# A change to a kernel

A Trainium2 kernel in Tile. Each change is traced through the code before it is run; then its result is given, and at the end why.

## The inputs

From the reference program:

~~~python
kernel_name = 'mk_adaln_d1_jaxref_r4_9b2dc8'
~~~

The reference program's inputs, by name, type and shape:

~~~text
L0_attn_x: float32 [4, 512, 512]
L0_attn_ln1_g: float32 [512]
L0_attn_ln1_b: float32 [512]
L0_attn_ln2_g: float32 [512]
L0_attn_ln2_b: float32 [512]
L0_attn_tm_decay: float32 [512]
L0_attn_tm_first: float32 [512]
L0_attn_tm_mk: float32 [1, 1, 512]
L0_attn_tm_mv: float32 [1, 1, 512]
L0_attn_tm_mr: float32 [1, 1, 512]
L0_attn_Wk: float32 [512, 512]
L0_attn_Wv: float32 [512, 512]
L0_attn_Wr: float32 [512, 512]
L0_attn_Wo: float32 [512, 512]
L0_attn_cm_mk: float32 [1, 1, 512]
L0_attn_cm_mr: float32 [1, 1, 512]
L0_attn_Wkey: float32 [2048, 512]
L0_attn_Wval: float32 [512, 2048]
L0_attn_Wcr: float32 [512, 512]
L0_ffn_Wsh_up: float32 [2, 512, 256]
L0_ffn_Wsh_down: float32 [2, 256, 512]
L0_ffn_Wrt_up: float32 [16, 512, 256]
L0_ffn_Wrt_down: float32 [16, 256, 512]
L0_ffn_W_router: float32 [512, 16]
L0_c: float32 [4, 512]
L0_wmod: float32 [512, 3072]
~~~

## The kernel

This version passes the check below. Parts that the changes do not touch are left out, as marked.

~~~python
from contextlib import ExitStack
import concourse.bass as bass
import concourse.tile as tile
from concourse import mybir
from concourse.masks import make_identity
from concourse._compat import with_exitstack
F32 = mybir.dt.float32
I32 = mybir.dt.int32
AF = mybir.ActivationFunctionType
ALU = mybir.AluOpType
AX = mybir.AxisListType
P = 128
B, T, H = 4, 512, 512
NT = T // P
NK = H // P
FF = 4 * H
NF = FF // P
NG = FF // H
D = 256
ND = D // P
E_SH, E_RT = 2, 16
# ... lines 22 to 34 stand in the diff
(SA, CA, GA, SB, CB, GB) = range(6)
@with_exitstack
def adaln_block(
    ctx: ExitStack,
    tc: tile.TileContext,
    x: bass.AP,
    c_t: bass.AP,
    w_mod: bass.AP,
    vecs: bass.AP,
    wk_t: bass.AP,
    wv_t: bass.AP,
    wr_t: bass.AP,
    wo_t: bass.AP,
    wkey_t: bass.AP,
    wval_t: bass.AP,
    wcr_t: bass.AP,
    sh_up: bass.AP,
    sh_down: bass.AP,
    rt_up: bass.AP,
    rt_down: bass.AP,
    w_router: bass.AP,
    out: bass.AP,
):
    tc_guard = tc.manual_schedule(engines={getattr(mybir.EngineType, e) for e in ("PE", "DVE", "Activation", "Pool", "SP")})
    ctx.enter_context(tc_guard)
    nc = tc.nc
    SMALL = dict(allow_small_or_imprecise_dtypes=True)
    const = ctx.enter_context(tc.tile_pool(name="const", bufs=1))
    wpool = ctx.enter_context(tc.tile_pool(name="w", bufs=8))
    tpool = ctx.enter_context(tc.tile_pool(name="t", bufs=N_ROW_TILES))
    stat = ctx.enter_context(tc.tile_pool(name="stat", bufs=8))
    dram = ctx.enter_context(tc.tile_pool(name="dram", bufs=1, space=bass.MemoryType.DRAM))
# ... lines 67 to 73 stand in the diff
    def load_w(src, name, parts=1):
        w = w_tile(name)
        n = NK // parts
        rows = src.rearrange("(k p) o -> p k o", p=P)
        for i in range(parts):
            nc.sync.dma_start(w[:, i * n : (i + 1) * n, :], rows[:, i * n : (i + 1) * n, :])
        return w
    def load_mod(i, parts=1):
        return load_w(w_mod[:, i * H : (i + 1) * H], f"wmod_{i}", parts)
    def load_x(b, t, name):
        xt = row_tile(name)
        nc.sync.dma_start(xt, x[b, t * P : (t + 1) * P, :])
        return xt
    cs = const.tile([P, NK, B], F32, tag="cs", name="cs")
    nc.sync.dma_start(cs, c_t)
    vec = const.tile([P, 10, NK], F32, tag="vec", name="vec")
# ... lines 90 to 96 left out
    ident = const.tile([P, P], F32, tag="ident", name="ident")
    make_identity(nc, ident)
    minus_half = const.tile([P, 1], F32, tag="mhalf", name="minus_half")
    nc.gpsimd.memset(minus_half, -0.5)
    ones = const.tile([P, H], F32, tag="ones", name="ones")
    nc.gpsimd.memset(ones, 1.0)
    cs_wide = const.tile([P, NK, 32], F32, tag="cs_wide", name="cs_wide")
    nc.gpsimd.memset(cs_wide, 0.0)
    csig = const.tile([P, NK, B], F32, tag="csig", name="csig")
# ... lines 106 to 108 left out
    warm = bank("ps_warm", "acc")
    for i in range(N_WARM):
        nc.tensor.matmul(warm, ident, ones, start=(i == 0), stop=(i == N_WARM - 1))
    mod_d = dram.tile([6, B, H], F32, tag="mod", name="mod_d")
    def mod_products(rows):
        ps = bank(f"ps_mod_{rows[0]}", "acc")
        for k in range(NK):
            for j, i in enumerate(rows):
                nc.tensor.matmul(
# ... lines 118 to 122 left out
                    tile_position=(0, 32 * j),
                )
        return ps
    def mod_rows(rows, ps):
        row = row_tile(f"row_{rows[0]}")
        n_gates = sum(i in (GA, GB) for i in rows)
        if n_gates:
            at = slice(0, 32 * n_gates)
# ... lines 131 to 134 left out
        for j, i in enumerate(rows):
            at = slice(32 * j, 32 * j + B)
# ... lines 137 to 141 left out
    def spread(i, b):
        t = row_tile(f"mod_{i}_{b}")
        nc.sync.dma_start(t, mod_d[i, b : b + 1, :].broadcast_to([P, H]))
        return t
    def spread_first(i):
        ps = bank(f"ps_first_{i}", "ps")
# ... lines 148 to 176 left out
        nc.scalar.activation(n, src, AF.Identity, scale=rstd, bias=nm)
        return n
    def turned(xn, k, name, tag):
        ps = bank(f"ps_t_{name}_{k}", tag)
# ... lines 181 to 185 left out
        nc.scalar.activation(hT, ps, AF.Identity, scale=vec[:, gain, k : k + 1], bias=vec[:, bias, k : k + 1])
# ... lines 187 to 189 left out
        nc.scalar.activation(t, hT, AF.Copy, scale=vec[:, m, k : k + 1])
# ... lines 191 to 209 left out
    def mix_steps(xn, gain, bias, mixes, out, name, tag):
        ps = turned(xn, 0, name, tag)
        late = []
        yield
        for k in range(NK):
            ready, late = late, []
# ... lines 216 to 227 left out
    def time_front(b):
        xt = x1s[b]
# ... lines 230 to 254 left out
        yield from mix_steps(xn, LN1_G, LN1_B, (MK, MV, MR), time_mixes[b], f"ln1_{b}", "acc")
    def channel_front(b, tag):
        xt = x1s[b]
        s, xn = {}, {}
        for half in (0, 2, 4):
# ... lines 260 to 298 left out
        nc.scalar.activation(e2, ps_k, AF.Relu, scale=-1.0, bias=over[:, 1, m : m + 1])
        nc.scalar.activation(e1, ps_k, AF.Relu, bias=over[:, 0, m : m + 1])
        nc.scalar.activation(e2, e2, AF.Exp, scale=-1.0)
        nc.scalar.activation(e1, e1, AF.Exp, scale=-1.0)
        nc.scalar.activation(e1, e1, AF.Copy, scale=0.0)
# ... lines 304 to 312 left out
        nc.scalar.activation(er, ps_r, AF.Exp, scale=-1.0)
# ... lines 314 to 320 left out
        ps = bank(f"ps_k_{b}_{m}")
# ... lines 322 to 327 left out
        ps = bank(f"ps_v_{b}_{m}", tag)
# ... lines 329 to 334 left out
        ps = bank(f"ps_r_{b}_{m}")
# ... lines 336 to 346 left out
    def time_first():
        b = 0
        rws[b] = []
        xt = x1s[b]
# ... lines 351 to 392 left out
        rows = (GA, GB, CB, SB)
        ps = mod_products(rows)
# ... lines 395 to 415 left out
    def load_keys(b, p):
        lo = wpool.tile([P, 4, H], F32, tag="w", name=f"keys_{b}_{p}_lo")
        hi = wpool.tile([P, 4, H], F32, tag="w", name=f"keys_{b}_{p}_hi")
        blocks = [lo[:, i, :] for i in range(4)] + [hi[:, i, :] for i in range(3)]
        keys[b, p] = [t.rearrange("p (k f) -> p k f", k=NK // 2) for t in blocks]
        if b == 0:
            for i, f, h in ((A11, 0, 0), (A12, 0, 1), (S3, 1, 0), (A22, 1, 1)):
                at = f * (FF // 2) + p * HT
                rows = wkey_t[h * HT : (h + 1) * HT, at : at + HT]
# ... lines 425 to 436 left out
    def keep_keys(p):
        lo, hi = loaded.pop(p)
# ... lines 439 to 443 left out
    def load_quarter(b, q):
# ... lines 445 to 447 left out
        else:
            i, j = divmod(q, 2)
            rows = wval_t[i * (FF // 2) : (i + 1) * (FF // 2), j * HT : (j + 1) * HT]
            nc.sync.dma_start(w, rows.rearrange("(k p) o -> p k o", p=P))
        return w
    def value_sums():
        def load(n):
            t = [row_tile(f"wsum_{n}_{q}", (P, 2, HT)) for q in range(4)]
            for q in range(4):
                i, j = divmod(q, 2)
                at = i * (FF // 2) + n * 2 * P
                rows = wval_t[at : at + 2 * P, j * HT : (j + 1) * HT]
                nc.sync.dma_start(t[q], rows.rearrange("(k p) o -> p k o", p=P))
            return t
        def store(n, t):
            at = slice(n * 2 * HT, (n + 1) * 2 * HT)
# ... lines 464 to 481 left out
    def front_and_sums():
        sums = value_sums()
        next(sums)
        for i, _ in enumerate(channel_front(0, "acc")):
# ... lines 486 to 488 left out
        drain(gate_terms(0))
        yield
        drain(sums)
# ... lines 492 to 498 left out
    def channel_mix(b):
# ... lines 500 to 529 left out
        def gate(i, j, v, out):
            nc.scalar.activation(out, v, AF.Sigmoid)
            both = out.rearrange("p (t o) -> p t o", t=2)
            row = ga[:, None, j * HT : (j + 1) * HT].broadcast_to([P, 2, HT])
# ... lines 534 to 538 left out
        X = bank(f"ps_gx_{b}", "acc")
        gate_product(X, left["A11"], gate_block(0, 0), True)
        g1 = copied("g1", X)
# ... lines 542 to 597 left out
        for p in range(N_PAIR):
            k = keys.pop((b, p))
            X = bank(f"ps_kx_{b}_{p}", "acc")
# ... lines 601 to 633 left out
        def product(q, acts, ps, fresh, done=None, mid=None):
            w = quarters.pop((b, q))
            for half in range(2):
# ... lines 637 to 652 left out
                if done is not None:
# ... lines 654 to 657 left out
        def result(i, j, part):
            sr = srs[i, j]
            nc.vector.tensor_mul(sr, sr, part)
# ... lines 661 to 663 left out
        X = bank(f"ps_x_{b}", "acc")
        get(2)
        yield from product(Q11, a11, X, True, minus(a11, a21, a11), late)
        c1 = copied("c1", X)
        Y = bank(f"ps_y_{b}", "acc")
        get(3)
        yield from product(T2, a11, Y, True)
        u2 = row_tile(f"u2_{b}")
        nc.vector.tensor_add(u2, c1, Y)
        Z = bank(f"ps_z_{b}", "acc")
# ... lines 674 to 678 left out
        yield from product(Q21, a12, X, False, minus(a12, a12, a11))
        result(0, 0, X)
        get(6)
        yield from product(T3, a21, Y, False)
        nc.vector.tensor_add(c5, c5, Y)
        result(1, 1, c5)
        if b + 1 < B:
            load_keys(b + 1, 0)
            gas[b + 1] = spread(GA, b + 1)
        yield from product(Q22, a12, Z, False)
        nc.vector.tensor_add(u2, u2, Z)
        result(0, 1, u2)
        yield from product(T4, a22, Y, False)
# ... lines 692 to 710 stand in the diff
    def table(name, n=NT):
        return stat.tile([P, n, E_RT], F32, tag=name, name=name, bufs=1)
    def channel_back(b):
        last = b == B - 1
        cb, sb = spread(CB, b), spread(SB, b)
        xt = x1s[b]
        s, xn = {}, {}
        def pause(n):
            for _ in range(n if last else 0):
                yield
        def m(t):
            xn[t] = row_tile(f"h3r_{b}_{t}")
            modulated(xn[t], xt[t], s[t], cb, sb)
# ... lines 724 to 726 left out
        def chunk(k, ps):
            h = row_tile(f"h3_{b}_{k}", (P, T))
            if last and k % 2:
                nc.vector.tensor_copy(h, ps)
            else:
                nc.scalar.activation(h, ps, AF.Copy)
            h3s[b].append(h)
        for t in range(NT):
            s[t] = statistics(xt[t], f"ln3_{b}_{t}")
# ... lines 736 to 743 left out
        if not last:
            yield
        if last:
            pss = [bank(f"ps_t_ln3_{b}_{k}", "acc") for k in range(NK)]
            for t in range(NT):
                for k in range(NK):
                    nc.tensor.transpose(pss[k][:, t * P : (t + 1) * P], xn[t][:, k * P : (k + 1) * P], ident)
# ... lines 751 to 755 left out
        else:
            for half in (0, 2):
                pss = [turned(xn, k, f"ln3_{b}", "ps") for k in (half, half + 1)]
# ... lines 759 to 762 left out
        ps = bank(f"ps_l_{b}")
# ... lines 764 to 775 left out
        wide = [P, NT, E_RT]
        tiles = slice(b * NT, (b + 1) * NT)
        def widened(t):
            return t[:, :, None].broadcast_to(wide)
        def each(t):
            return t[:, None, :].broadcast_to(wide)
        logits = table("logits")
        nc.vector.tensor_reduce(
            logits,
            ps_l.rearrange("p (t k e) -> p t k e", t=NT, k=NK)[:, :, :, :E_RT].rearrange("p t k e -> p t e k"),
            AX.X,
            ALU.add,
        )
        red, total, probs = small("red", NT), small("total", NT), table("probs")
        nc.vector.tensor_reduce(red, logits, AX.X, ALU.max)
        nc.vector.tensor_tensor(probs, logits, widened(red), ALU.subtract)
        nc.scalar.activation(probs, probs, AF.Exp)
        yield
        nc.vector.tensor_reduce(total, probs, AX.X, ALU.add)
        nc.vector.reciprocal(total, total)
        nc.vector.tensor_tensor(probs, probs, widened(total), ALU.mult)
        for i in range(TOP):
            top, pick = gates[:, i, tiles], picks[i][:, tiles, :]
            nc.vector.tensor_reduce(top, probs, AX.X, ALU.max)
            nc.vector.tensor_tensor(pick, probs, widened(top), ALU.is_equal)
            nc.vector.tensor_tensor(pick, pick, each(order), ALU.mult)
            rank = small("rank", NT)
            nc.vector.tensor_reduce(rank, pick, AX.X, ALU.max)
            nc.vector.tensor_tensor(pick, pick, widened(rank), ALU.is_equal)
            if i == 0:
                nc.vector.scalar_tensor_tensor(probs, pick, -2.0, probs, ALU.mult, ALU.add)
        both = table("both")
        nc.vector.tensor_add(both, picks[0][:, tiles, :], picks[1][:, tiles, :])
        yield
        yield from pause(1)
        ps_n = bank(f"ps_n_{b}")
        W = NT * E_RT
        for j, mat in enumerate((ones[:, :P], ahead)):
            nc.tensor.matmul(ps_n[:, j * W : (j + 1) * W], mat, both.rearrange("p t e -> p (t e)"), start=True, stop=True)
        yield
# ... lines 816 to 866 stand in the diff
            for t in range(NT):
                n = b * NT + t
                nc.vector.tensor_scalar(
                    at_row[i][:, t, :], ramp, row_of[:, i, t : t + 1], number[:, n : n + 1], ALU.is_equal, ALU.mult
                )
# ... lines 872 to 897 stand in the diff
                        stop=(i == TOP - 1 and t == NT - 1),
# ... lines 899 to 945 stand in the diff
    def load_shared(e):
        wu, wd = expert_tile(f"wsh_{e}")
        nc.sync.dma_start(wu, sh_up[e].rearrange("(k p) d -> p k d", p=P))
        nc.sync.dma_start(wd, sh_down[e].rearrange("(k p) h -> p k h", p=P))
        return wu, wd
    def shared_up(b, halves=False):
        mids[b] = []
        for wu, _ in shared:
            for m in range(ND):
                ps = bank(f"ps_up_sh_{b}_{len(mids[b])}")
                for k in range(NK):
                    nc.tensor.matmul(
                        ps, wu[:, k, m * P : (m + 1) * P], h3s[b][k], start=(k == 0), stop=(k == NK - 1)
                    )
                    if halves and k % 2:
                        yield
                act = row_tile(f"mid_{b}_{len(mids[b])}", (P, T))
                nc.scalar.activation(act, ps, AF.Gelu)
                mids[b].append(act)
                if not halves:
                    yield
        h3s[b] = None
    def down_products(b, t, ps, js):
        for j in js:
            nc.tensor.matmul(
                ps,
                mids[b][j][:, t * P : (t + 1) * P],
                shared[j // ND][1][:, j % ND, :],
# ... lines 974 to 976 left out
    def scaled_onto(b, t, part):
        add = row_tile(f"add_{b}_{t}")
        nc.vector.tensor_mul(add, part, gbs[b])
        nc.vector.tensor_add(x1s[b][t], x1s[b][t], add)
    def down_bank(b, t):
        return bank(f"ps_down_sh_{b}_{t}", "acc")
    def shared_down(b, halves=False):
        for t in range(NT):
            ps = down_bank(b, t)
            if halves:
                down_products(b, t, ps, (0, 1))
                yield
                down_products(b, t, ps, (2, 3))
                yield
            else:
                down_products(b, t, ps, range(4))
# ... lines 993 to 1015 stand in the diff
            nc.tensor.transpose(ps[:, k * P : (k + 1) * P], xg[:, k * P : (k + 1) * P], ident)
        xt = row_tile(f"xt_{s}", (P, NK, P))
        nc.vector.tensor_copy(xt.rearrange("p k t -> p (k t)"), ps)
        return s, xt, wu, wd
    def up(s, xt, wu, wd):
        ps = bank(f"ps_up_{s}")
        for k in range(NK):
            nc.tensor.matmul(ps[:, :D], xt[:, k, :], wu[:, k, :], start=(k == 0), stop=(k == NK - 1))
        act = row_tile(f"act_{s}", (P, D))
        nc.scalar.activation(act, ps[:, :D], AF.Gelu)
        return s, act, wd
    def turn_mid(s, act, wd):
        ps = bank(f"ps_at_{s}", "acc")
        for j in range(ND):
            nc.tensor.transpose(ps[:, j * P : (j + 1) * P], act[:, j * P : (j + 1) * P], ident)
        at = row_tile(f"at_{s}", (P, ND, P))
        nc.vector.tensor_copy(at.rearrange("p k t -> p (k t)"), ps[:, : ND * P])
        return s, at, wd
    def down(s, at, wd):
        ps = bank(f"ps_down_{s}", "acc")
        for j in range(ND):
            nc.tensor.matmul(ps, at[:, j, :], wd[:, j, :], start=(j == 0), stop=(j == ND - 1))
# ... lines 1038 to 1057 stand in the diff
        got[b, t] = []
        for c in range(TOP):
            y = row_tile(f"y_{c}_{n}")
# ... lines 1061 to 1080 stand in the diff
        nc.sync.dma_start(out[b, t * P : (t + 1) * P, :], x1s[b][t])
    def weave(main, back, plan=()):
        plan = iter(plan)
        for _ in main:
            for _ in range(next(plan, 1)):
                next(back, None)
    def drain(back):
        for _ in back:
            pass
    def chained(*parts):
        for p in parts:
            yield from p()
    inv = const.tile([P, 5, NK], F32, tag="inv", name="inv")
    nc.vector.tensor_scalar(inv, vec[:, MK : CR + 1, :], -1.0, 1.0, ALU.mult, ALU.add)
    over = const.tile([P, 2, NK], F32, tag="over", name="over")
    nc.vector.tensor_scalar(over[:, 0, :], vec[:, FIRST, :], -NEG, None, ALU.add)
    nc.vector.tensor_scalar(over[:, 1, :], vec[:, FIRST, :], -1.0, NEG, ALU.mult, ALU.add)
    first = time_first()
    next(first)
    order = const.tile([P, E_RT], F32, tag="order", name="order")
    nc.gpsimd.iota(order, pattern=[[-1, E_RT]], base=E_RT, channel_multiplier=0, **SMALL)
    ramp = const.tile([P, P], F32, tag="ramp", name="ramp")
    nc.gpsimd.iota(ramp, pattern=[[1, P]], base=0, channel_multiplier=0, **SMALL)
# ... lines 1104 to 1111 stand in the diff
    )
    square = [P, E_RT, E_RT]
    upto = const.tile(square, F32, tag="upto", name="upto")
    nc.gpsimd.affine_select(
        upto,
        ones[:, 0:1, None].broadcast_to(square),
        pattern=[[1, E_RT], [-1, E_RT]],
        base=0,
        channel_multiplier=0,
        compare_op=ALU.is_ge,
        fill=0.0,
    )
    router = const.tile([P, NK, 32], F32, tag="router", name="router")
    nc.gpsimd.memset(router, 0.0)
    back = time_front(1)
    for _ in range(4):
        next(back)
    weave(first, back, (1, 1, 1, 1, 0, 0, 0))
    drain(back)
    for b in range(1, B):
        if b + 1 < B:
            back = chained(lambda: time_front(b + 1))
        else:
# ... lines 1135 to 1137 left out
            gas[0] = spread(GA, 0)
        weave(time_mix(b), back, (2, 2, 1, 2) if b == 1 else ())
        drain(back)
    nc.sync.dma_start(router[:, :, :E_RT], w_router.rearrange("(k p) e -> p k e", p=P))
    for b in range(B):
        parts = []
        if b + 1 < B:
            parts.append(lambda: channel_front(b + 1, "ps"))
        if b >= 1:
            parts.append(lambda: channel_back(b - 1))
        if b + 1 < B:
            parts.append(lambda: gate_terms(b + 1))
        back = chained(*parts)
# ... lines 1151 to 1204 stand in the diff
        for j in range(4):
            nc.tensor.matmul(
                ps[:, :HT],
                mids[B - 1][j][:, (NT - 1) * P :],
                shared[j // ND][1][:, j % ND, at],
                start=(j == 0),
                stop=(j == 3),
            )
        add = row_tile(f"add_last_{at.start}", (P, HT))
        nc.vector.tensor_mul(add, ps[:, :HT], gbs[B - 1][:, at])
        nc.vector.tensor_add(last[:, at], last[:, at], add)
        nc.sync.dma_start(out[B - 1, (NT - 1) * P :, at], last[:, at])
_VECS = ["ln1_g", "ln1_b", "ln2_g", "ln2_b", "tm_first", "tm_mk", "tm_mv", "tm_mr", "cm_mk", "cm_mr"]
def kernel(**inputs):
# ... lines 1219 to 1225 left out
    laid = {
# ... lines 1227 to 1230 left out
        "wk_t": a["L0_attn_Wk"].T,
        "wv_t": a["L0_attn_Wv"].T,
        "wr_t": a["L0_attn_Wr"].T,
        "wo_t": a["L0_attn_Wo"].T,
        "wkey_t": a["L0_attn_Wkey"].T,
        "wval_t": a["L0_attn_Wval"].T,
        "wcr_t": a["L0_attn_Wcr"].T,
        "sh_up": a["L0_ffn_Wsh_up"],
        "sh_down": a["L0_ffn_Wsh_down"],
        "rt_up": a["L0_ffn_Wrt_up"],
        "rt_down": a["L0_ffn_Wrt_down"],
# ... lines 1242 to 1244 left out
    arrays, args = {}, []
    for name, v in laid.items():
# ... lines 1247 to 1249 left out
        args.append(nc.dram_tensor(f"in_{name}_dram", v.shape, dt, kind="ExternalInput").ap())
    args.append(nc.dram_tensor("out_0_dram", (B, T, H), F32, kind="ExternalOutput").ap())
# ... lines 1252 to 1255 left out
~~~

## The check

Each version is built for the chip and then run in the instruction-level simulator with its race detector on. The run must end, and the outputs must be finite and agree with the reference within bounds. A version can fail by a data race, a semaphore race, a deadlock, NaN or inf, wrong values, a read of memory that it has not written, or a refusal by the build. The simulator fills memory that was never written with NaN and refuses most reads of bytes that still belong to an earlier tile. Tile gives a tile its slot at its first write; tiles of one tag take their slots in the order in which the code first writes them, while other ready work may be reordered; a deadlock over slots is found when the kernel is built.

## Change 1, to the kernel above

~~~diff
--- before.py
+++ after.py
@@ -22,13 +22,16 @@
 TOP = 2
 N = B * T
 NTT = B * NT
-N_SLOT = (TOP * N - E_RT) // P + E_RT
-ROWS = N_SLOT * P
-N_FIRST = 41
-N_SURE = TOP * (B - 1) * T // P
+PAIR = 2 * P
+SURE = PAIR + 32
+N_SURE = 2 * E_RT + E_RT * 32 // P
+N_LIST = N_SURE + E_RT
+N_OVER = TOP * -(-(N - SURE) // P)
+ROWS = (N_SURE + 1) * P
 EPS = 1e-5
 N_ROW_TILES = 64
 N_WARM = 6
+N_OWN = 16
 AHEAD = 3
 NEG = -1e38
 (LN1_G, LN1_B, LN2_G, LN2_B, FIRST, MK, MV, MR, CK, CR) = range(10)
@@ -67,7 +70,13 @@
     psum = ctx.enter_context(tc.tile_pool(name="psum", bufs=4, space=bass.MemoryType.PSUM))
     def bank(name, tag="ps"):
         return psum.tile([P, 512], F32, tag=tag, name=name)
+    own, own_w = [], []
     def row_tile(name, shape=(P, H)):
+        if own:
+            t = own[0]
+            own.append(own.pop(0))
+            t = t[: shape[0], : shape[1] * (shape[2] if len(shape) > 2 else 1)]
+            return t.rearrange("p (a b) -> p a b", b=shape[2]) if len(shape) > 2 else t
         return tpool.tile(list(shape), F32, tag="t", name=name)
     def w_tile(name):
         return wpool.tile([P, NK, H], F32, tag="w", name=name)
@@ -692,19 +701,18 @@
         nc.vector.tensor_add(c1, c1, Y)
         result(1, 0, c1)
         channel_mixes[b] = None
-    def slots_by(b):
-        return (TOP * (b + 1) * T - E_RT) // P + E_RT
     gates = const.tile([P, TOP, NTT], F32, tag="gates", name="gates")
     picks = [const.tile([P, NTT, E_RT], F32, tag=f"pick_{i}", name=f"pick_{i}") for i in range(TOP)]
     sums = const.tile([P, NTT + 1, E_RT], F32, tag="sums", name="sums")
-    begun = const.tile([P, B + 1, E_RT], F32, tag="begun", name="begun")
-    base = const.tile([P, B + 1], F32, tag="base", name="base")
-    off_last = const.tile([P, E_RT], F32, tag="off_last", name="off_last")
+    places = const.tile([P, NTT, E_RT], F32, tag="places", name="places")
+    to_row = const.tile([P, 3, E_RT], F32, tag="to_row", name="to_row")
     pos_i = const.tile([P, TOP, NTT], I32, tag="pos_i", name="pos_i")
-    token_sum = const.tile([N_SLOT, P], F32, tag="token_sum", name="token_sum")
-    token = const.tile([P, N_SLOT], I32, tag="token", name="token")
-    behind = const.tile([1, N_SLOT], F32, tag="behind", name="behind")
-    expert = [const.tile([1, n], I32, tag=f"expert_{n}", name=f"expert_{n}") for n in (N_SURE, N_SLOT)]
+    token_sum = const.tile([N_LIST, P], F32, tag="token_sum", name="token_sum")
+    token = const.tile([P, N_LIST], I32, tag="token", name="token")
+    over_list = const.tile([P, E_RT], F32, tag="over_list", name="over_list")
+    over_token = const.tile([P, 1], I32, tag="over_token", name="over_token")
+    over_expert = const.tile([1, 1], I32, tag="over_expert", name="over_expert")
+    extra = const.tile([P, E_RT], F32, tag="extra", name="extra")
     used = const.tile([1, 1], I32, tag="used", name="used")
     def small(name, n, dtype=F32):
         return stat.tile([P, n], dtype, tag=name, name=name, bufs=1)
@@ -816,51 +824,38 @@
         for t in range(NT):
             n = b * NT + t
             nc.vector.tensor_add(sums[:, n + 1, :], sums[:, n, :], ps_n[:, t * E_RT : (t + 1) * E_RT])
-        place = table("place")
+        place = places[:, tiles, :]
         nc.vector.tensor_tensor(
             place, sums[:, tiles, :], ps_n[:, W:].rearrange("p (t e) -> p t e", e=E_RT)[:, :NT], ALU.add
         )
-        fill, fill_i = small("fill", E_RT), small("fill_i", E_RT, I32)
-        nc.vector.tensor_scalar(fill, sums[:, (b + 1) * NT, :], float(P - 1), None, ALU.add)
-        nc.vector.tensor_copy(fill_i, fill)
-        nc.vector.tensor_scalar(fill_i, fill_i, 7, None, ALU.arith_shift_right)
-        nc.vector.tensor_copy(begun[:, b + 1, :], fill_i)
-        new, ends, off = small("new", E_RT), small("ends", E_RT), small("off", E_RT)
-        nc.vector.tensor_sub(new, begun[:, b + 1, :], begun[:, b, :])
-        sq = row_tile(f"sq_{b}", (P, E_RT, E_RT))
-        nc.vector.tensor_tensor(sq, upto, new[:, None, :].broadcast_to([P, E_RT, E_RT]), ALU.mult)
-        nc.vector.tensor_reduce(ends, sq, AX.X, ALU.add)
-        nc.vector.scalar_tensor_tensor(off, ends, base[:, b : b + 1], begun[:, b + 1, :], ALU.add, ALU.subtract)
-        if b == 0:
-            nc.vector.scalar_tensor_tensor(place, each(off), float(P), place, ALU.mult, ALU.add)
-            nc.vector.tensor_copy(off_last, off)
-        else:
-            step, ge = small("step", E_RT), table("ge")
-            nc.vector.tensor_sub(step, off, off_last)
-            nc.vector.tensor_tensor(ge, place, each(begun_rows[b]), ALU.is_ge)
-            nc.vector.tensor_tensor(ge, ge, each(step), ALU.mult)
-            nc.vector.tensor_tensor(ge, ge, each(off_last), ALU.add)
-            nc.vector.scalar_tensor_tensor(place, ge, float(P), place, ALU.mult, ALU.add)
+        row, ge = table("row"), table("ge")
+        nc.vector.tensor_tensor(row, place, each(to_row[:, 0, :]), ALU.add)
+        for i, bound in ((1, PAIR), (2, SURE)):
+            nc.vector.scalar_tensor_tensor(ge, place, float(bound), each(to_row[:, i, :]), ALU.is_ge, ALU.mult)
+            nc.vector.tensor_tensor(row, row, ge, ALU.add)
+        nc.vector.tensor_scalar(ge, place, float(SURE + P), float(4 * N_LIST * P), ALU.is_ge, ALU.mult)
+        nc.vector.tensor_tensor(row, row, ge, ALU.add)
         if not last:
             yield
         pos = stat.tile([P, TOP, NT], F32, tag="pos", name=f"pos_{b}", bufs=1)
         for i in range(TOP):
-            nc.vector.tensor_tensor(probs, picks[i][:, tiles, :], place, ALU.mult)
+            nc.vector.tensor_tensor(probs, picks[i][:, tiles, :], row, ALU.mult)
             nc.vector.tensor_reduce(pos[:, i, :], probs, AX.X, ALU.add)
         part = stat.tile([P, TOP, NT], I32, tag="part", name=f"part_{b}", bufs=1)
         slot_of, row_of = (stat.tile([P, TOP, NT], F32, tag=n, name=f"{n}_{b}", bufs=1) for n in ("slot_of", "row_of"))
-        nc.vector.tensor_copy(pos_i[:, :, tiles], pos)
-        nc.vector.tensor_scalar(part, pos_i[:, :, tiles], 7, None, ALU.arith_shift_right)
+        whole = pos_i[:, :, tiles]
+        nc.vector.tensor_copy(whole, pos)
+        nc.vector.tensor_scalar(part, whole, 7, None, ALU.arith_shift_right)
         nc.vector.tensor_copy(slot_of, part)
-        nc.vector.tensor_scalar(part, pos_i[:, :, tiles], P - 1, None, ALU.bitwise_and)
+        nc.vector.tensor_scalar(part, whole, P - 1, None, ALU.bitwise_and)
         nc.vector.tensor_copy(row_of, part)
-        at_slot = row_tile(f"at_slot_{b}", (P, TOP, NT, N_SLOT))
+        at_slot = row_tile(f"at_slot_{b}", (P, TOP, NT, N_LIST))
         at_row = [row_tile(f"at_row_{b}_{i}", (P, NT, P)) for i in range(TOP)]
         for i in range(TOP):
-            shape = [P, NT, N_SLOT]
+            shape = [P, NT, N_LIST]
             nc.vector.tensor_tensor(
                 at_slot[:, i],
-                ramp[:, None, :N_SLOT].broadcast_to(shape),
+                ramp[:, None, :N_LIST].broadcast_to(shape),
                 slot_of[:, i, :, None].broadcast_to(shape),
                 ALU.is_equal,
             )
@@ -872,26 +867,27 @@
         yield
         if last:
             ps = bank(f"ps_rows_{b}")
-            nc.tensor.matmul(ps[:, :N_SLOT], token_sum, ident[:N_SLOT, :N_SLOT], start=True, stop=False)
+            nc.tensor.matmul(ps[:, :N_LIST], token_sum, ident[:N_LIST, :N_LIST], start=True, stop=False)
         yield from pause(3)
         if last:
             for i in range(TOP):
                 for t in range(NT):
                     nc.tensor.matmul(
-                        ps[:, :N_SLOT],
+                        ps[:, :N_LIST],
                         at_row[i][:, t, :],
                         at_slot[:, i, t, :],
                         start=False,
                         stop=(i == TOP - 1 and t == NT - 1),
                     )
-            nc.vector.tensor_copy(token, ps[:, :N_SLOT])
+            nc.vector.tensor_copy(token, ps[:, :N_LIST])
+            nc.vector.tensor_copy(over_list, ps[:, N_SURE:N_LIST])
             yield
         else:
             ps = bank(f"ps_rows_{b}")
             for i in range(TOP):
                 for t in range(NT):
                     nc.tensor.matmul(
-                        ps[:N_SLOT, :P],
+                        ps[:N_LIST, :P],
                         at_slot[:, i, t, :],
                         at_row[i][:, t, :],
                         start=(i == 0 and t == 0),
@@ -899,47 +895,40 @@
                     )
             yield
             if b == 0:
-                nc.vector.tensor_copy(token_sum, ps[:N_SLOT, :P])
+                nc.vector.tensor_copy(token_sum, ps[:N_LIST, :P])
             else:
-                nc.vector.tensor_add(token_sum, ps[:N_SLOT, :P], token_sum)
-        nc.vector.tensor_scalar(ends[0:1, :], ends[0:1, :], base[0:1, b : b + 1], None, ALU.add)
-        half = N_SLOT // 2 + 1
-        tab, count = row_tile(f"behind_{b}", (1, half, E_RT)), row_tile(f"count_{b}", (1, N_SLOT))
-        for lo in (0, half):
-            hi = min(lo + half, N_SLOT)
-            shape = [1, hi - lo, E_RT]
-            nc.vector.tensor_tensor(
-                tab[:, : hi - lo],
-                ends[0:1, None, :].broadcast_to(shape),
-                ramp[0:1, lo:hi, None].broadcast_to(shape),
-                ALU.is_le,
-            )
-            nc.vector.tensor_reduce((count if b else behind)[:, lo:hi], tab[:, : hi - lo], AX.X, ALU.add)
-        if b:
-            nc.vector.tensor_add(behind, behind, count)
-        if b >= B - 2:
-            e = expert[b - (B - 2)]
-            nc.vector.tensor_copy(e, behind[:, : e.shape[1]])
-            nc.vector.tensor_scalar(e, e, E_RT - 1, None, ALU.bitwise_and)
-        if last:
-            nc.vector.tensor_copy(used, ends[0:1, E_RT - 1 : E_RT])
+                nc.vector.tensor_add(token_sum, ps[:N_LIST, :P], token_sum)
+        nc.vector.tensor_scalar(row_of, row_of, float(N_SURE * P), None, ALU.add)
+        nc.vector.tensor_tensor(pos, pos, row_of, ALU.min)
+        nc.vector.tensor_copy(whole, pos)
+        yield
+    def over_tables():
+        cnt, first, hot = small("cnt", E_RT), small("first", 1), small("hot", E_RT)
+        cnt_i = small("cnt_i", E_RT, I32)
+        nc.vector.tensor_scalar(cnt, sums[:, NTT, :], -float(SURE), 0.0, ALU.add, ALU.max)
+        nc.vector.scalar_tensor_tensor(hot, cnt, 0.0, order, ALU.is_gt, ALU.mult)
+        nc.vector.tensor_reduce(first, hot, AX.X, ALU.max)
+        nc.vector.tensor_tensor(hot, hot, first.broadcast_to([P, E_RT]), ALU.is_equal)
+        nc.vector.tensor_tensor(hot, hot, over_list, ALU.mult)
+        nc.vector.tensor_scalar(first, first, -1.0, float(E_RT), ALU.mult, ALU.add)
+        nc.vector.tensor_scalar(first, first, float(E_RT - 1), None, ALU.min)
+        nc.vector.tensor_copy(over_expert, first[0:1, :])
+        nc.vector.tensor_reduce(first, hot, AX.X, ALU.add)
+        nc.vector.tensor_copy(over_token, first)
+        nc.vector.tensor_scalar(cnt, cnt, float(P - 1), None, ALU.add)
+        nc.vector.tensor_copy(cnt_i, cnt)
+        nc.vector.tensor_scalar(cnt_i, cnt_i, 7, None, ALU.arith_shift_right)
+        nc.vector.tensor_copy(extra, cnt_i)
+        nc.vector.tensor_reduce(first, extra, AX.X, ALU.add)
+        nc.vector.tensor_copy(used, first[0:1, :])
+    y_d = dram.tile([ROWS, H], F32, tag="y_d", name="y_d")
+    over_d = dram.tile([N_OVER * P, H], F32, tag="over_d", name="over_d")
+    def expert_tile(name):
+        if own_w:
+            w = own_w[0]
+            own_w.append(own_w.pop(0))
         else:
-            nc.vector.tensor_reduce(base[:, b + 1 : b + 2], begun[:, b + 1, :], AX.X, ALU.add)
-            begun_rows[b + 1] = const.tile([P, E_RT], F32, tag=f"begun_rows_{b + 1}", name=f"begun_rows_{b + 1}")
-            nc.vector.tensor_scalar(begun_rows[b + 1], begun[:, b + 1, :], float(P), None, ALU.mult)
-            if b:
-                nc.vector.scalar_tensor_tensor(step, new, 0.0, step, ALU.is_gt, ALU.mult)
-                nc.vector.tensor_add(off_last, off_last, step)
-        yield
-    begun_rows = {}
-    y_d = dram.tile([ROWS, H], F32, tag="y_d", name="y_d")
-    def clear_rest():
-        zero = row_tile("zero")
-        nc.gpsimd.memset(zero, 0.0)
-        for s in range(N_FIRST, N_SLOT):
-            nc.sync.dma_start(y_d[s * P : (s + 1) * P, :], zero)
-    def expert_tile(name):
-        w = wpool.tile([P, NK * D + ND * H], F32, tag="w", name=name)
+            w = wpool.tile([P, NK * D + ND * H], F32, tag="w", name=name)
         wu = w[:, : NK * D].rearrange("p (k d) -> p k d", k=NK)
         wd = w[:, NK * D :].rearrange("p (k h) -> p k h", k=ND)
         return wu, wd
@@ -993,23 +982,97 @@
             scaled_onto(b, t, ps)
             if not halves:
                 yield
-    def fetch_weights(s):
-        e = nc.sync.value_load(expert[s >= N_SURE][0:1, s : s + 1], min_val=0, max_val=E_RT - 1)
+    def load_expert(e):
+        wu, wd = expert_tile(f"wrt_{e}")
+        nc.sync.dma_start(wu, rt_up[e].rearrange("(k p) d -> p k d", p=P))
+        nc.sync.dma_start(wd, rt_down[e].rearrange("(k p) h -> p k h", p=P))
+        return wu, wd
+    def fetch_weights(s, expert):
+        e = nc.sync.value_load(expert, min_val=0, max_val=E_RT - 1)
         wu, wd = expert_tile(f"wrt_{s}")
         nc.sync.dma_start(wu, rt_up[bass.ds(e, 1)].rearrange("o (k p) d -> p (o k) d", p=P))
         nc.sync.dma_start(wd, rt_down[bass.ds(e, 1)].rearrange("o (k p) h -> p (o k) h", p=P))
         return wu, wd
-    def fetch_rows(s):
+    def fetch_rows(s, tokens):
         xg = row_tile(f"xg_{s}")
         nc.gpsimd.indirect_dma_start(
             out=xg,
             out_offset=None,
             in_=h3_d,
-            in_offset=bass.IndirectOffsetOnAxis(ap=token[:, s : s + 1], axis=0),
+            in_offset=bass.IndirectOffsetOnAxis(ap=tokens, axis=0),
         )
         return xg
-    def fetch(s):
-        return (fetch_rows(s), *fetch_weights(s))
+    rows, wrt = {}, {}
+    xts, acts, xt_rest, act_rest = {}, {}, {}, {}
+    def fetch_pair(e):
+        for q in range(2):
+            rows[e, q] = fetch_rows(2 * e + q, token[:, 2 * e + q : 2 * e + q + 1])
+        if e % 4 == 0:
+            s = 2 * E_RT + e // 4
+            rows[e // 4] = fetch_rows(s, token[:, s : s + 1])
+    def turn_rest(g):
+        xg = rows.pop(g)
+        ps = bank(f"ps_xr_{g}")
+        for k in range(NK):
+            nc.tensor.transpose(ps[:, k * P : (k + 1) * P], xg[:, k * P : (k + 1) * P], ident)
+        xt_rest[g] = row_tile(f"xr_{g}", (P, NK, P))
+        nc.vector.tensor_copy(xt_rest[g].rearrange("p k t -> p (k t)"), ps)
+        act_rest[g] = row_tile(f"ar_{g}", (P, ND, 4, 32))
+    def turn_pair(e):
+        xg = [rows.pop((e, q)) for q in range(2)]
+        pss = [bank(f"ps_xt_{e}_{h}") for h in range(2)]
+        xts[e] = [row_tile(f"xt_{e}_{k}", (P, SURE)) for k in range(NK)]
+        for k in range(NK):
+            at = pss[k // 2][:, (k % 2) * PAIR : (k % 2 + 1) * PAIR]
+            for q in range(2):
+                nc.tensor.transpose(at[:, q * P : (q + 1) * P], xg[q][:, k * P : (k + 1) * P], ident)
+            nc.vector.tensor_copy(xts[e][k][:, :PAIR], at)
+        if e % 4 == 0:
+            turn_rest(e // 4)
+        for k in range(NK):
+            nc.vector.tensor_copy(xts[e][k][:, PAIR:], xt_rest[e // 4][:, k, (e % 4) * 32 : (e % 4 + 1) * 32])
+    def up_pair(e):
+        xt = xts.pop(e)
+        acts[e] = row_tile(f"ap_{e}", (P, ND, PAIR))
+        for m in range(ND):
+            ps = bank(f"ps_up_{e}_{m}")
+            for k in range(NK):
+                nc.tensor.matmul(
+                    ps[:, :SURE], wrt[e][0][:, k, m * P : (m + 1) * P], xt[k], start=(k == 0), stop=(k == NK - 1)
+                )
+            nc.scalar.activation(acts[e][:, m, :], ps[:, :PAIR], AF.Gelu)
+            nc.scalar.activation(act_rest[e // 4][:, m, e % 4, :], ps[:, PAIR:SURE], AF.Gelu)
+    def down_pair(e):
+        act = acts.pop(e)
+        for q in range(2):
+            ps = bank(f"ps_down_{e}_{q}", "acc")
+            for m in range(ND):
+                nc.tensor.matmul(
+                    ps, act[:, m, q * P : (q + 1) * P], wrt[e][1][:, m, :], start=(m == 0), stop=(m == ND - 1)
+                )
+            y = row_tile(f"y_{e}_{q}")
+            if q:
+                nc.vector.tensor_copy(y, ps)
+            else:
+                nc.scalar.activation(y, ps, AF.Copy)
+            keep(2 * e + q, y)
+        if e % 4 == 3:
+            down_rest(e // 4)
+    def down_rest(g):
+        ps = bank(f"ps_down_r_{g}", "acc")
+        for m in range(ND):
+            for j in range(4):
+                nc.tensor.matmul(
+                    ps[32 * j : 32 * (j + 1), :],
+                    act_rest[g][:, m, j, :],
+                    wrt[4 * g + j][1][:, m, :],
+                    start=(m == 0),
+                    stop=(m == ND - 1),
+                    tile_position=(0, 32 * j),
+                )
+        y = row_tile(f"y_r_{g}")
+        nc.scalar.activation(y, ps, AF.Copy)
+        keep(2 * E_RT + g, y)
     def turn(s, xg, wu, wd):
         ps = bank(f"ps_xt_{s}")
         for k in range(NK):
@@ -1038,20 +1101,103 @@
         y = row_tile(f"y_{s}")
         nc.scalar.activation(y, ps, AF.Copy)
         return s, y
-    def keep(s, y):
-        nc.sync.dma_start(y_d[s * P : (s + 1) * P, :], y)
-    def slots(lo, hi, ready=None):
-        steps = [turn, up, turn_mid, down, keep]
+    def keep(s, y, into=y_d):
+        nc.sync.dma_start(into[s * P : (s + 1) * P, :], y)
+    def general():
+        own_w.extend([wpool.tile([P, NK * D + ND * H], F32, tag="w", name=f"own_w_{i}") for i in range(6)])
+        own.extend([row_tile(f"own_{i}") for i in range(N_OWN)])
+        sq, ends, off = row_tile("sq", (P, E_RT, E_RT)), small("ends", E_RT), small("off", E_RT)
+        nc.vector.tensor_tensor(sq, upto, extra[:, None, :].broadcast_to([P, E_RT, E_RT]), ALU.mult)
+        nc.vector.tensor_reduce(ends, sq, AX.X, ALU.add)
+        nc.vector.tensor_sub(off, ends, extra)
+        nc.vector.tensor_scalar(off, off, float(P), -float(SURE), ALU.mult, ALU.add)
+        wide = [P, NTT, E_RT]
+        there, work = row_tile("there", wide), row_tile("work", wide)
+        nc.vector.tensor_tensor(there, places, off[:, None, :].broadcast_to(wide), ALU.add)
+        at = const.tile([P, TOP, NTT], I32, tag="over_at", name="over_at")
+        over_gates = const.tile([P, TOP, NTT], F32, tag="over_gates", name="over_gates")
+        ps = bank("ps_over")
+        token_g = const.tile([P, N_OVER], I32, tag="token_g", name="token_g")
+        for i in range(TOP):
+            v = row_tile(f"v_{i}", (P, 3, NTT))
+            over, place, slot = (v[:, n, :] for n in range(3))
+            whole = row_tile(f"whole_{i}", (P, 2, NTT)).bitcast(I32)
+            nc.vector.tensor_tensor(work, picks[i], places, ALU.mult)
+            nc.vector.tensor_reduce(over, work, AX.X, ALU.add)
+            nc.vector.tensor_scalar(over, over, float(SURE), None, ALU.is_ge)
+            nc.vector.tensor_tensor(work, picks[i], there, ALU.mult)
+            nc.vector.tensor_reduce(place, work, AX.X, ALU.add)
+            nc.vector.tensor_tensor(place, place, over, ALU.mult)
+            nc.vector.tensor_copy(at[:, i, :], place)
+            nc.vector.tensor_tensor(over_gates[:, i, :], gates[:, i, :], over, ALU.mult)
+            nc.vector.tensor_tensor(gates[:, i, :], gates[:, i, :], over_gates[:, i, :], ALU.subtract)
+            nc.vector.tensor_copy(whole[:, 0, :], place)
+            nc.vector.tensor_scalar(whole[:, 1, :], whole[:, 0, :], 7, None, ALU.arith_shift_right)
+            nc.vector.tensor_copy(slot, whole[:, 1, :])
+            nc.vector.tensor_scalar(whole[:, 1, :], whole[:, 0, :], P - 1, None, ALU.bitwise_and)
+            nc.vector.tensor_copy(place, whole[:, 1, :])
+            nc.vector.tensor_scalar(slot, slot, 1.0, None, ALU.add)
+            nc.vector.tensor_tensor(slot, slot, over, ALU.mult)
+            nc.vector.tensor_scalar(slot, slot, -1.0, None, ALU.add)
+            shape = [P, NTT, N_OVER]
+            at_slot = row_tile(f"over_slot_{i}", shape)
+            nc.vector.tensor_tensor(
+                at_slot,
+                ramp[:, None, :N_OVER].broadcast_to(shape),
+                slot[:, :, None].broadcast_to(shape),
+                ALU.is_equal,
+            )
+            for n in range(NTT):
+                if n % NT == 0:
+                    at_row = row_tile(f"over_row_{i}_{n}", (P, NT, P))
+                nc.vector.tensor_scalar(
+                    at_row[:, n % NT, :], ramp, place[:, n : n + 1], number[:, n : n + 1], ALU.is_equal, ALU.mult
+                )
+                nc.tensor.matmul(
+                    ps[:, :N_OVER],
+                    at_row[:, n % NT, :],
+                    at_slot[:, n, :],
+                    start=(i == 0 and n == 0),
+                    stop=(i == TOP - 1 and n == NTT - 1),
+                )
+        nc.vector.tensor_copy(token_g, ps[:, :N_OVER])
+        shape = [1, N_OVER, E_RT]
+        tab, behind = row_tile("tab", shape), row_tile("behind", (1, N_OVER))
+        expert = const.tile([1, N_OVER], I32, tag="expert", name="expert")
+        nc.vector.tensor_tensor(
+            tab, ends[0:1, None, :].broadcast_to(shape), ramp[0:1, :N_OVER, None].broadcast_to(shape), ALU.is_le
+        )
+        nc.vector.tensor_reduce(behind, tab, AX.X, ALU.add)
+        nc.vector.tensor_scalar(behind, behind, float(E_RT - 1), None, ALU.min)
+        nc.vector.tensor_copy(expert, behind)
+        def fetch(s):
+            name = N_SURE + 1 + s
+            return s, fetch_rows(name, token_g[:, s : s + 1]), *fetch_weights(name, expert[0:1, s : s + 1])
+        steps = [turn, up, turn_mid, down, lambda s, y: keep(s, y, over_d)]
         flight = [None] * len(steps)
-        ready = ready or [fetch(s) for s in range(lo, lo + AHEAD)]
-        for s in range(lo, hi + len(steps) - 1):
-            args = (s, *ready.pop(0)) if s < hi else None
+        ready = [fetch(0)]
+        for s in range(N_OVER + len(steps) - 1):
+            args = ready.pop(0) if s < N_OVER else None
             for i, step in enumerate(steps):
                 done = step(*args) if args is not None else None
                 args, flight[i] = flight[i], done
-            if s + AHEAD < hi:
-                ready.append(fetch(s + AHEAD))
-            yield s
+            if s + 1 < N_OVER:
+                ready.append(fetch(s + 1))
+        for b in range(B):
+            for t in range(NT):
+                for i in range(TOP):
+                    n = b * NT + t
+                    y = row_tile(f"over_y_{i}_{n}")
+                    nc.gpsimd.indirect_dma_start(
+                        out=y,
+                        out_offset=None,
+                        in_=over_d,
+                        in_offset=bass.IndirectOffsetOnAxis(ap=at[:, i, n : n + 1], axis=0),
+                    )
+                    nc.vector.tensor_scalar(y, y, over_gates[:, i, n : n + 1], None, ALU.mult)
+                    scaled_onto(b, t, y)
+        own.clear()
+        own_w.clear()
     got = {}
     def gather(b, t):
         n = b * NT + t
@@ -1061,20 +1207,23 @@
             nc.gpsimd.indirect_dma_start(
                 out=y,
                 out_offset=None,
-                in_=y_d[: slots_by(b) * P, :],
+                in_=y_d,
                 in_offset=bass.IndirectOffsetOnAxis(ap=pos_i[:, c, n : n + 1], axis=0),
             )
             got[b, t].append(y)
     def gates_of(b, t):
         n = b * NT + t
         return [gates[:, c, n : n + 1] for c in range(TOP)]
-    def routed(b, t, engine=None):
+    def routed_and(b, t, ps):
         g0, g1 = gates_of(b, t)
         y0, y1 = got.pop((b, t))
-        if engine is nc.vector:
-            nc.vector.tensor_scalar(y1, y1, g1, None, ALU.mult)
-        else:
-            nc.scalar.activation(y1, y1, AF.Copy, scale=g1)
+        nc.vector.scalar_tensor_tensor(y0, y0, g0, ps, ALU.mult, ALU.add)
+        nc.vector.scalar_tensor_tensor(y0, y1, g1, y0, ALU.mult, ALU.add)
+        scaled_onto(b, t, y0)
+    def routed(b, t):
+        g0, g1 = gates_of(b, t)
+        y0, y1 = got.pop((b, t))
+        nc.scalar.activation(y1, y1, AF.Copy, scale=g1)
         nc.vector.scalar_tensor_tensor(y0, y0, g0, y1, ALU.mult, ALU.add)
         scaled_onto(b, t, y0)
     def store_out(b, t):
@@ -1104,8 +1253,10 @@
     number = const.tile([P, NTT], F32, tag="number", name="number")
     nc.gpsimd.iota(number, pattern=[[P, NTT]], base=0, channel_multiplier=1, **SMALL)
     nc.gpsimd.memset(sums[:, 0, :], 0.0)
-    nc.gpsimd.memset(begun[:, 0, :], 0.0)
-    nc.gpsimd.memset(base[:, 0:1], 0.0)
+    for i, (step, start) in enumerate(
+        ((PAIR, 0), (32 - PAIR, 2 * E_RT * P - PAIR), (P - 32, (N_SURE - 2 * E_RT) * P - 32))
+    ):
+        nc.gpsimd.iota(to_row[:, i, :], pattern=[[step, E_RT]], base=start, channel_multiplier=0, **SMALL)
     ahead = const.tile([P, P], F32, tag="ahead", name="ahead")
     nc.gpsimd.affine_select(
         ahead, ones[:, :P], pattern=[[1, P]], base=0, channel_multiplier=-1, compare_op=ALU.is_gt, fill=0.0
@@ -1151,54 +1302,73 @@
         plan = {0: [1] * 3 + [0] * 16, B - 1: [1] * 4 + [0, 0, 1] * 4}
         weave(channel_mix(b), back, plan.get(b, ()))
         drain(back)
-        if b == 0:
-            clear_rest()
     shared = [load_shared(e) for e in range(E_SH)]
-    gbs = [spread(GB, b) for b in range(B)]
+    gbs = [spread(GB, b) for b in range(1)]
     mids = [None] * B
-    weights = [fetch_weights(s) for s in range(AHEAD)]
+    wrt = {e: load_expert(e) for e in range(6)}
     cover = [(shared_up, 0), (shared_up, 1), (shared_down, 0)]
     back = channel_back(B - 1)
     weave(chained(*[lambda f=f, b=b: f(b, True) for f, b in cover]), back)
     drain(back)
-    ready = [(fetch_rows(s), *weights[s]) for s in range(AHEAD)]
-    groups = chained(lambda: shared_down(1), lambda: shared_up(2))
-    last_ups = shared_up(B - 1)
-    at = [slots_by(b) + 5 for b in range(B - 1)]
-    for s in slots(0, N_FIRST, ready):
-        if s >= slots_by(0) - 1 and (s - slots_by(0)) % 2:
-            next(groups, None)
-        for b in range(B - 2):
-            if 0 <= s - at[b] < NT:
-                gather(b, s - at[b])
-            if 0 <= s - at[b] - 2 < NT:
-                routed(b, s - at[b] - 2)
-            if 0 <= s - at[b] - 3 < NT:
-                store_out(b, s - at[b] - 3)
-        if s >= slots_by(B - 2) + 4:
-            for t in range(2):
-                gather(B - 2, 2 * (s - slots_by(B - 2) - 4) + t)
-        if s >= N_FIRST:
+    for e in range(2):
+        fetch_pair(e)
+    between, last_ups = shared_up(2), shared_up(3)
+    turn_pair(0)
+    next(between)
+    for e in range(E_RT):
+        if e + 2 < E_RT:
+            fetch_pair(e + 2)
+        if e + 1 < E_RT:
+            turn_pair(e + 1)
+        else:
+            single = turn(N_SURE, fetch_rows(N_SURE, over_token), *over_weights)
+        up_pair(e)
+        if e == 1:
+            over_tables()
+        next(between, None)
+        if e:
+            down_pair(e - 1)
+        if e % 4 == 0 and e:
+            for n in range(e + 2, min(e + 6, E_RT)):
+                wrt[n] = load_expert(n)
+            if e + 6 > E_RT:
+                over_weights = fetch_weights(N_SURE, over_expert)
+                gbs += [spread(GB, b) for b in range(1, B)]
+    single = up(*single)
+    next(last_ups)
+    down_pair(E_RT - 1)
+    single = turn_mid(*single)
+    next(last_ups)
+    keep(*down(*single))
+    n_used = nc.values_load(used[0:1, 0:1], min_val=0, max_val=N_OVER)
+    with tc.If(n_used > 1):
+        general()
+    tiles = [(b, t) for b in range(B) for t in range(NT)]
+    for bt in tiles[:4]:
+        gather(*bt)
+    ahead_of = iter(tiles[4:])
+    for t in range(NT):
+        if t < 2:
             next(last_ups)
-    drain(groups)
-    drain(last_ups)
-    for t in range(NT // 2):
-        routed(B - 2, t, nc.vector)
-    n_used = nc.values_load(used[0:1, 0:1], min_val=0, max_val=N_SLOT)
-    with tc.If(n_used > N_FIRST):
-        drain(slots(N_FIRST, N_SLOT))
-    for t in range(NT):
-        gather(B - 1, t)
-    rest = [(B - 2, t) for t in range(NT // 2, NT)] + [(B - 1, t) for t in range(NT)]
-    routed(*rest.pop(0))
-    for n in range(2 * NT - 1):
-        b, t = B - 2 + n // NT, n % NT
+        if t:
+            routed(0, t - 1)
+            store_out(0, t - 1)
+            gather(*next(ahead_of))
+    for n in range(3 * NT - 1):
+        b, t = 1 + n // NT, n % NT
         ps = down_bank(b, t)
         down_products(b, t, ps, range(4))
-        scaled_onto(b, t, ps)
+        if n == 0:
+            routed(0, NT - 1)
+            store_out(0, NT - 1)
+            gather(*next(ahead_of))
+        routed_and(b, t, ps)
         store_out(b, t)
-        if rest:
-            routed(*rest.pop(0))
+        for bt in ahead_of:
+            gather(*bt)
+            break
+        if n == 3 * NT - 3:
+            routed(B - 1, NT - 1)
     last = x1s[B - 1][NT - 1]
     for at in (slice(0, HT), slice(HT, H)):
         ps = bank(f"ps_last_{at.start}", "acc")
~~~

### Trace

1. The diff in order.
 - Constants: `PAIR`=256, `SURE`=288, `N_SURE`=32+4=36, `N_LIST`=52, `N_OVER`=2·14=28, `ROWS`=37·128=4736.
 - `row_tile`: a ring `own` may serve the tile.
 - Const tiles: `begun`, `base`, `off_last`, `behind`, `expert` go. `places`, `to_row`, `over_list`, `over_token`, `over_expert`, `extra` come.
 - `channel_back`: row computed from fixed expert capacity; `over_tables` added; `clear_rest` removed; `expert_tile` gains the ring `own_w`.
 - Expert code: `fetch_pair`, `turn_pair`, `turn_rest`, `up_pair`, `down_pair`, `down_rest`.
 - `general()` sits under `tc.If(n_used > 1)`; `routed_and` is new; three `iota` fill `to_row`; the main tail is rewritten.

2. Row arithmetic. `to_row` 0 is 256e. At place ≥ 256 it adds -224e+3840, giving 32e+4096+(place-256). At place ≥ 288 it adds 96e+480, giving 128e+4608+(place-288). For e=15: place 0 gives 3840, 255 gives 4095, 256 gives 4576, 287 gives 4607, 288 gives 6528. These are the list ranges 0..31, 32..35, 36..51. Place ≥ 416 adds 4·52·128=26624, so its slot is at least 208, beyond any `ramp[:, None, :N_LIST]`, and it is dropped. All values are exact in fp32.

3. Can a gather leave `y_d`? `row_of` gets +4608, then `ALU.min` with `pos`. A pos below 4608 survives; a larger one becomes 4608+(pos & 127), at most 4735 < 4736. The add to `row_of` follows the `at_row` uses in code order, and Tile orders the WAR. In bounds.

4. Is each `y_d` row written before it is gathered? `keep(2 * e + q, y)` covers blocks 0..31, `keep(2 * E_RT + g, y)` covers 32..35, and `keep(*down(*single))` covers 36. All precede the gathers in the code, and `in_=y_d` names the whole tensor, so Tile holds the gathers behind the stores. The loss of `clear_rest` leaves no hole.

5. `over_tables` at e=1. `sums[:, NTT, :]` holds totals on all partitions, through the `ones` matmul. `order`=16-e, so `first` is 16-e of the lowest overflowing expert. With none, `first`=0, `hot` is all ones, `over_list` is zero, the token is 0, and the expert is min(16,15)=15, legal for `max_val=E_RT - 1`. `over_list` comes from `ps[:, N_SURE:N_LIST]`, one PSUM input for VectorE. `used` is the sum of ceil((cnt-288)/128). With one overflow block the single slot is exact; with more, `general` runs. Right in both cases.

6. Token list shapes. `token_sum` is [52,128] against `ident[:52,:52]`, giving [128,52]. `at_slot` is 2·4·52=416 floats in a 512-float slot. Empty list entries hold 0, a valid token.

7. Pair path. `turn_pair(0)` takes two banks, then `turn_rest(0)` a third; tag `ps` has 4. Each `xts` tile gets columns 0..255 from PSUM and 256..287 from `xt_rest`. `up_pair` writes `ps[:, :288]`, inside one bank, with 4 k steps. `act_rest[g][:, m, e % 4, :]` is filled by e=4g..4g+3, and `down_rest(g)` runs after `down_pair(4g+3)`, which follows `up_pair(4g+3)`. For g=3, `down_pair(15)` comes after the loop. Nothing is read unwritten.

8. Do the four groups in `down_rest` disturb each other's accumulation? Each writes `ps[32 * j : 32 * (j + 1), :]`, one quadrant, with `start=(m == 0)`. The Trainium skill's PSUM page says that a start clears the bank's bits only on the quadrants written, and that groups in different quadrants are independent. They are column tiles, not row tiles, matching `tile_position=(0, 32 * j)`. The finished sums are intact.

9. Tag `w`, bufs 8: shared 2 + `wrt` 0..5 = 8. At e=4, `down_pair(3)` and `down_rest(0)` come first, so experts 0..3 have no later reader; 6..9 load. At e=8, 4..7 are dead; 10..13 load. At e=12, 8..11 are dead; 14, 15 and the over expert load. Each is used afterwards (`wrt[6]` at e=6, `over_weights` at e=15). `general` takes 6 after all of them are spent, with 2 shared. No wait points at a later instruction in the code.

10. Tag `t`, bufs 64. Around e=3: 16 `x1s`, 1 gate row, 4+4 mids, 4 `h3s[3]`, then 5 gathered rows, 8 `xts`, 2 `xt_rest`, 2 `act_rest`, 2 acts and a few y, about 50. At `general`: 16+4+10+4=34, plus 16 own, 50. In the tail, eight to ten gathered tiles beside about 36. No cycle is visible.

11. `general` ring, 16 tiles: `sq`, `there`, `work` are 0..2, i=0 takes 3..9, i=1 takes 10..15 and 0. `there` and `work` survive until `tab` and `behind` take 1 and 2, when they are finished with. Per slot five tiles are taken and each lives at most two trips, under 16. The largest view is `over_row`, 512 floats. First writes go 0,1,2,3… in order. All 28 `over_d` blocks are written before their gathers. Gates for overflowing picks go to zero in `gates`, so the duplicate rows in block 36 add zero times a finite value.

12. Tail. Four gathers, then three in the t loop, one at n=0, then one after each n up to n=7: 16. `routed_and` at n takes tile 4+n, gathered already. `routed(0, 3)` is at n=0 and `routed(3, 3)` at n=9. Row (3,3)'s shared part is the last block. `shared_down(0)` covers b=0, and `last_ups` gets four nexts, two beside the single and two at t=0,1, before `mids[3]` is read. `gbs` has four entries by e=12. Complete.

13. Space. `t` takes 128 KiB and `w` 64 KiB. The printed `const` and `stat` tiles come to about 14 KiB, and the hidden statistics tags are not printed, so the total cannot be formed. About 208 KiB is usable by the Trainium skill; the net growth is about 1 KiB, `places` (1024 bytes) leading. This leaves a real but unshown risk of refusal.

14. Operands. `iota` writes SBUF on GpSimd. `scalar_tensor_tensor(y0, y0, g0, ps, …)` has one PSUM input. `value_load(over_expert)` takes a whole [1,1] tile, and tiles already act as access patterns in `both.rearrange`. Names such as `rows`, `tiles` and `first` are rebound only locally inside the nested functions.

15. Forecast. No fault follows from the printed lines. The riskiest new access is the clamped gather from `y_d`, closed by `ALU.min` and the stores to blocks 0..36; after it comes the SBUF margin. A pass is expected.

Verdict before the run: it passes the check (chance of passing: 77 in 100).

### Result

The version passed the check. It also gave the right result on a Trainium2 chip.

## Why change 1 passed

A near version deadlocked:

~~~text
DeadlockException: Deadlock detected!
Tile wrt_37_5991 (needed by I-5845, BassTileConditionalBlock from kernel.py::1338) is waiting for a slot of tag 'w' of pool 'w' (bufs=8); only 2 of that tag's slots are held (by wsh_0_4398, wsh_1_4401), but this control-flow block can't start until as many are free as its body uses.
If the tiles on a line above must be live at the same time, raise bufs= for their tag or give some of them another tag.
  line 1416, in kernel: with _tile.TileContext(nc) as tc:
~~~

From that version to this one:

~~~diff
--- before.py
+++ after.py
@@ -71,5 +71,5 @@
     def bank(name, tag="ps"):
         return psum.tile([P, 512], F32, tag=tag, name=name)
-    own = []
+    own, own_w = [], []
     def row_tile(name, shape=(P, H)):
         if own:
@@ -925,5 +925,9 @@
     over_d = dram.tile([N_OVER * P, H], F32, tag="over_d", name="over_d")
     def expert_tile(name):
-        w = wpool.tile([P, NK * D + ND * H], F32, tag="w", name=name)
+        if own_w:
+            w = own_w[0]
+            own_w.append(own_w.pop(0))
+        else:
+            w = wpool.tile([P, NK * D + ND * H], F32, tag="w", name=name)
         wu = w[:, : NK * D].rearrange("p (k d) -> p k d", k=NK)
         wd = w[:, NK * D :].rearrange("p (k h) -> p k h", k=ND)
@@ -1101,4 +1105,5 @@
         nc.sync.dma_start(into[s * P : (s + 1) * P, :], y)
     def general():
+        own_w.extend([wpool.tile([P, NK * D + ND * H], F32, tag="w", name=f"own_w_{i}") for i in range(6)])
         own.extend([row_tile(f"own_{i}") for i in range(N_OWN)])
         sq, ends, off = row_tile("sq", (P, E_RT, E_RT)), small("ends", E_RT), small("off", E_RT)
@@ -1171,5 +1176,5 @@
         steps = [turn, up, turn_mid, down, lambda s, y: keep(s, y, over_d)]
         flight = [None] * len(steps)
-        ready = [fetch(s) for s in range(AHEAD)]
+        ready = [fetch(0)]
         for s in range(N_OVER + len(steps) - 1):
             args = ready.pop(0) if s < N_OVER else None
@@ -1177,6 +1182,6 @@
                 done = step(*args) if args is not None else None
                 args, flight[i] = flight[i], done
-            if s + AHEAD < N_OVER:
-                ready.append(fetch(s + AHEAD))
+            if s + 1 < N_OVER:
+                ready.append(fetch(s + 1))
         for b in range(B):
             for t in range(NT):
@@ -1193,4 +1198,5 @@
                     scaled_onto(b, t, y)
         own.clear()
+        own_w.clear()
     got = {}
     def gather(b, t):
~~~

The place most likely to break is the body under `with tc.If(n_used > 1):`. The message gives the rule: while tiles that its body does not use hold slots of a tag, the block cannot start until as many slots of that tag are free as its body takes.

In the near version, `expert_tile` called `wpool.tile` for every slot of `general`. N_OVER = 28, so the body asked for 28 tiles of tag `w`, beginning with `wrt_37`, since N_SURE + 1 + 0 = 37. The pool has 8 slots, and `wsh_0` and `wsh_1` hold 2 because `down_products` reads `shared` after the block. Six free slots are too few for that body. The message does not print the body's count, so 28 is read from the code.

In this version `general` takes its `w` tiles once, with `for i in range(6)`, and `expert_tile` rotates `own_w` after that. The need is 6, and 2 + 6 = 8. The six slots do come free: the last routed weights are read by `down(*single)`, before the block.

Six also cover the reuse. Slot s is fetched at the end of trip s - 1 and last read by `down` in trip s + 3, so about four sets are live. `own_w.clear()` ends the ring with the block. Tag `t` is already treated the same way, with `own` and N_OWN = 16.

The trace in hindsight. Step 9 decided it: two shared tiles plus six for `general` make 8, taken after the routed weights are spent. It did not name the rule that a conditional block, while tiles that its body does not use hold slots of a tag, needs at entry a free slot for every tile of that tag that its body takes, so it did not say why 28 separate tiles would fail; step 11 checked only the row-tile ring.



Step 13 rested on hidden statistics tags; the accepted build settles that the space fits. The pass also settles step 10's estimate of about 50 tiles at the block, as far as slots of tag `t` go, and step 14's operands. Whether the test's inputs made `n_used` exceed 1, and so ran `general`, is not shown.

To carry over. When a loop that takes pool tiles moves under `tc.If` while tiles that its body does not use hold slots of a tag across the block, count every tile of that tag that the body takes, not only those live together, against `bufs` less those held slots. A ring of tiles taken once makes that count the ring's size.
